# A change to a kernel

A Trainium2 kernel in Tile. Each change is traced through the code before it is run; then its result is given, and at the end why.

## The inputs

The reference program's inputs, by name, type and shape:

~~~text
x: float32 [625, 512]
src: int32 [20625]
dst: int32 [20625]
edge_type_4: int32 [20625]
edge_weight: float32 [20625]
L0_gnn_W_self: float32 [512, 512]
L0_gnn_b_self: float32 [512]
L0_gnn_W_rel: float32 [4, 512, 512]
L0_gnn_b_rel: float32 [4, 512]
L0_gnn_ln1_g: float32 [512]
L0_gnn_ln1_b: float32 [512]
L0_gnn_ln2_g: float32 [512]
L0_gnn_ln2_b: float32 [512]
L0_gnn_W_ffn1: float32 [512, 1024]
L0_gnn_b_ffn1: float32 [1024]
L0_gnn_W_ffn2: float32 [1024, 512]
L0_gnn_b_ffn2: float32 [512]
~~~

## The kernel

This version passes the check below. Parts that the changes do not touch are left out, as marked.

~~~python
from contextlib import ExitStack
import math
import concourse.bass as bass
import concourse.tile as tile
from concourse import mybir
from concourse.masks import make_identity
from concourse._compat import with_exitstack
F32 = mybir.dt.float32
F32R = mybir.dt.float32r
I32 = mybir.dt.int32
BF16 = mybir.dt.bfloat16
AF = mybir.ActivationFunctionType
ALU = mybir.AluOpType
P = 128
class EdgePlan:
    def __init__(self, n_nodes, n_tiles, n_free, nb):
        per_node = 1.0 + n_free / n_nodes
        def edge_of(node, sign):
            q = min(node, n_nodes) / n_nodes
            return node * per_node + sign * (4.0 * math.sqrt(n_free * q * (1.0 - q)) + 1.0)
        self.window = []
        for j in range(n_tiles):
# ... lines 23 to 30 left out
        self.blocks = [[b for b in range(nb) if lo < (b + 1) * P and hi > b * P] for lo, hi in self.window]
class Plan:
    class Op:
        pass
    def __init__(self, buffers):
        self.buffers, self.ops = dict(buffers), []
    def op(self, engine, us, fn, after=(), take=(), give=(), lag=0.08, rank=None, order=False):
        o = Plan.Op()
        o.engine, o.us, o.fn, o.take, o.give, o.lag, o.rank = engine, us, fn, list(take), list(give), lag, rank
        if engine == "PE":
            o.lag = max(lag, 0.25)
        o.after = [(a, a.us if order and a.engine == engine else a.us + (0.0 if a.engine == engine == "PE" else a.lag))
                   for a in after if a is not None]
        o.n, o.at, o.nexts = len(self.ops), None, []
        for a, _ in o.after:
            a.nexts.append(o)
        self.ops.append(o)
        return o
    def emit(self):
        for o in reversed(self.ops):
            o.tail = o.us + o.lag + max((b.tail for b in o.nexts), default=0.0)
        order = self.times()
        for o in order:
            if o.fn:
                o.fn()
    def times(self):
        left, order, t = list(self.ops), [], 0.0
# ... lines 58 to 88 left out
def gnn_layer(ctx, tc, x, edges, w_self, w_rel, w_ffn1, w_ffn2, rows_in, bf1_in, out, n_edges):
    nc = tc.nc
    N, D = out.shape
    R = w_rel.shape[0]
    F = w_ffn1.shape[1]
    NT = edges.shape[2]
    NB = -(-N // P)
    NP = NB * P
    KD = D // P
    KF = F // P
    EPS = 1e-5
    ep = EdgePlan(N, NT, n_edges - N, NB)
    plan = ep.blocks
    NC = R * NB
    HOTS = 4
    OUTER = (0, NB - 1)
    tiles_of = {b: [j for j in range(NT) if plan[j] == [b]] for b in OUTER}
    outer = [(b, tiles_of[b][0], len(tiles_of[b])) for b in OUTER]
    def window(b, j):
        return max(ep.window[j][0], b * P), min(ep.window[j][1], (b + 1) * P)
    PE, DVE, ACT = mybir.EngineType.PE, mybir.EngineType.DVE, mybir.EngineType.Activation
    const = ctx.enter_context(tc.tile_pool(name="const", bufs=1))
    work = ctx.enter_context(tc.tile_pool(name="work", bufs=2))
    dram = ctx.enter_context(tc.tile_pool(name="dram", bufs=1, space=bass.MemoryType.DRAM))
    ps = ctx.enter_context(tc.tile_pool(name="ps", bufs=4, space=bass.MemoryType.PSUM))
    ps_acc = ctx.enter_context(tc.tile_pool(name="ps_acc", bufs=3, space=bass.MemoryType.PSUM))
    ps_one = ctx.enter_context(tc.tile_pool(name="ps_one", bufs=1, space=bass.MemoryType.PSUM))
    early_stack = ctx.enter_context(ExitStack())
    early = early_stack.enter_context(tc.tile_pool(name="early", bufs=1))
    xs = const.tile([P, NB, D], F32, name="xs")
    brel_bc = early.tile([P, R * D], F32, name="brel_bc")
    rows = const.tile([P, 6 * D], F32, name="rows")
    ed = const.tile([P, 4, NT], I32, name="ed")
    ws_sb = const.tile([P, KD, D], F32, name="ws_sb")
    bf1 = const.tile([P, KF], F32, name="bf1")
    w1_sb = const.tile([P, KD, F], F32, name="w1_sb")
    w2_sb = const.tile([P, KF, D], F32, name="w2_sb")
    def load_x(b0, b1):
        nc.sync.dma_start(xs[:, b0:b1, :], x[b0 * P:b1 * P, :].rearrange("(b p) d -> p b d", p=P))
    def load_wr(r, ks=((0, KD),)):
        wr_sb.setdefault(r, None)
        if wr_sb[r] is None:
            wr_sb[r] = early.tile([P, KD, D], F32, tag="wr", name=f"wr_{r}", bufs=2)
        for k0, k1 in ks:
            nc.sync.dma_start(wr_sb[r][:, k0:k1, :],
                              w_rel[r, k0 * P:k1 * P, :].rearrange("(k p) n -> p k n", p=P))
    wr_sb = {}
    def load_rows(to, n0, n1):
        nc.sync.dma_start(to, bass.AP(tensor=rows_in.tensor, offset=rows_in.offset + n0,
                                      ap=[[0, P], [1, n1 - n0]]))
    load_x(0, 1)
# ... lines 140 to 144 left out
    load_rows(brel_bc[:, :D], 0, D)
    load_x(3, NB)
    nc.sync.dma_start(ed, edges)
    load_rows(brel_bc[:, D:], D, R * D)
    load_wr(1)
    load_rows(rows, R * D, (R + 6) * D)
    def later_loads(r):
        if r == 0:
            load_wr(2)
            nc.sync.dma_start(ws_sb, w_self.rearrange("(k p) n -> p k n", p=P))
            nc.sync.dma_start(bf1, bf1_in)
        if r == 1:
            load_wr(3)
            nc.sync.dma_start(w1_sb, w_ffn1.rearrange("(k p) f -> p k f", p=P))
        if r == 2:
            nc.sync.dma_start(w2_sb, w_ffn2.rearrange("(k p) n -> p k n", p=P))
    bself_bc, g1_bc, b1_bc, g2_bc, b2_bc, bf2_bc = (
        rows[:, i * D:(i + 1) * D] for i in range(6))
    zeros = const.tile([P, D], BF16, name="zeros")
    nc.vector.memset(zeros, 0.0)
    ident = const.tile([P, P], F32, name="ident")
    make_identity(nc, ident)
    ones = const.tile([P, 1], F32, name="ones")
    nc.vector.memset(ones, 1.0)
    gelu_of = const.tile([P, 1], F32, name="gelu_of")
    half = const.tile([P, 1], F32, name="half")
    nc.vector.memset(half, -0.5)
    rs_col = const.tile([P, 1], F32, name="rs_col")
    nc.vector.memset(rs_col, -8192.0)
    node_row = const.tile([P, NP], F32, name="node_row")
    nc.gpsimd.iota(node_row, pattern=[[1, NP]], base=0, channel_multiplier=0,
                   allow_small_or_imprecise_dtypes=True)
    def variance(in_, name):
        st = work.tile([P, 6], F32, tag="bn", name=f"st_{name}", bufs=HOTS)
        nc.vector.bn_stats(st, in_)
        return aggregate(st, name)
    def aggregate(st, name):
        mv = work.tile([P, 2], F32, tag="mv", name=f"mv_{name}", bufs=HOTS)
        nc.vector.bn_aggr(mv, st)
        t = work.tile([P, 3], F32, tag="rs", name=f"rs_{name}", bufs=HOTS)
        nc.vector.tensor_scalar(t[:, 0:1], mv[:, 1:2], EPS, None, op0=ALU.add)
        return mv[:, 0:1], t
    RS = -8192.0
    def rsqrt_pow(t, scale):
        v, y = t[:, 0:1], t[:, 1:2]
        nc.gpsimd.tensor_tensor(y, v, half, op=ALU.pow)
        if scale:
            nc.gpsimd.tensor_tensor(y, y, rs_col, op=ALU.mult)
        return y
    def turn(in_, name, n=KD):
        p = ps.tile([P, KD, P], F32, tag="ps", name=f"tp_{name}")
        for k in range(n):
            nc.tensor.transpose(p[:, k, :], in_[:, k * P:(k + 1) * P], ident)
        return p
    def transposed(dest, in_, i, name):
        n = dest.shape[1]
        nc.scalar.copy(dest[:, :, i * P:(i + 1) * P], turn(in_, name, n)[:, :n, :])
    z = const.tile([P, NB, D], F32, name="z")
    hT = const.tile([P, KD, NP], F32, tag="T", name="hT")
    def pre_norm(i, mean, t):
        rstd = rsqrt_pow(t, False)
        nb_ = work.tile([P, 1], F32, tag="nb", name=f"nb_{i}", bufs=4)
        nc.vector.tensor_scalar(nb_, mean, rstd, -1.0, op0=ALU.mult, op1=ALU.mult)
        for c in (slice(0, D // 2), slice(D // 2, D)) if i == 0 else (slice(0, D),):
            nc.scalar.activation(z[:, i, c], xs[:, i, c], AF.Relu, bias=nb_, scale=rstd)
    table = dram.tile([R * NP, D], F32, name="table")
    KEPT = 5
    kept = {}
    def table_rows(r, i, between=None):
        p = ps.tile([P, D], F32, tag="ps", name=f"pt_{r}_{i}")
        for k in range(KD):
            if k == KD // 2 and between:
                between()
            nc.tensor.matmul(p, hT[:, k, i * P:(i + 1) * P], wr_sb[r][:, k, :],
                             start=(k == 0), stop=(k == KD - 1))
        c = r * NB + i
        if c >= NC - KEPT:
            m = kept[c] = const.tile([P, D], F32, name=f"m_{c}")
        else:
            m = early.tile([P, D], F32, tag="msg", name=f"m_{c}", bufs=3)
        nc.vector.tensor_add(m, p, brel_bc[:, r * D:(r + 1) * D])
        row0 = r * NP + i * P
        nc.sync.dma_start(table[row0:row0 + P, :], m)
    def self_part(i):
        p = []
        def half_of(k0):
            if k0 == 0:
                p.append(ps.tile([P, D], F32, tag="ps", name=f"pz_{i}"))
            for k in range(k0, k0 + KD // 2):
                nc.tensor.matmul(p[0], hT[:, k, i * P:(i + 1) * P], ws_sb[:, k, :],
                                 start=(k == 0), stop=(k == KD - 1))
        def added():
            nc.vector.tensor_add(z[:, i, :], p[0], z[:, i, :])
        def keep():
            nc.sync.dma_start(z_kept[i * P:(i + 1) * P, :], z[:, i, :])
        return (lambda: half_of(0)), (lambda: half_of(KD // 2)), added, keep
    z_kept = dram.tile([NP, D], F32, name="z_kept")
    fl = const.tile([P, 3, NT], F32, name="fl")
    src_f, dst_f, typ_f = fl[:, 0, :], fl[:, 1, :], fl[:, 2, :]
    wgt = ed[:, 3, :].bitcast(F32)
    row_i = const.tile([P, NT], I32, name="row_i")
    n_out = const.tile([1, 1], I32, name="n_out")
    lim = early.tile([P, 4, NT], F32, name="lim")
# ... lines 248 to 251 left out
    def set_limits(a):
        j0 = 0
        for j in range(1, NT + 1):
            if j == NT or limits[j][a] != limits[j0][a]:
                nc.gpsimd.memset(lim[:, a, j0:j], float(limits[j0][a]))
                j0 = j
    def edge_columns():
        nc.vector.scalar_tensor_tensor(row_i, typ_f, float(NP), src_f, op0=ALU.mult, op1=ALU.add)
    def count_outside():
        nc.vector.tensor_tensor(lim[:, 0, :], dst_f, lim[:, 0, :], op=ALU.is_lt)
        nc.vector.tensor_tensor(lim[:, 1, :], dst_f, lim[:, 1, :], op=ALU.is_ge)
        nc.vector.tensor_scalar(lim[:, 3, :], lim[:, 2, :], float(ep.width), None, op0=ALU.is_ge)
        nc.vector.tensor_scalar(lim[:, 2, :], lim[:, 2, :], 0.0, None, op0=ALU.is_lt)
        cnt = const.tile([P, 1], F32, name="cnt")
        nc.vector.reduce_sum(cnt, lim.rearrange("p a t -> p (a t)"), axis=mybir.AxisListType.X)
        def total():
            pcnt = ps.tile([P, D], F32, tag="ps", name="pcnt")
            nc.tensor.matmul(pcnt[0:1, 0:1], cnt, ones, start=True, stop=True)
            nc.vector.tensor_copy(n_out, pcnt[0:1, 0:1])
        return total
    NE = sum(n for _, _, n in outer)
    GW = D // NC
    outer_tiles = [(b, j) for b, j0, n in outer for j in range(j0, j0 + n)]
    bank_of = []
    for b, j in outer_tiles:
        lo, hi = window(b, j)
        if not bank_of or bank_of[-1][0] != b or hi - bank_of[-1][1] > GW:
            bank_of.append([b, lo, hi])
        else:
            bank_of.append(bank_of[-1])
            bank_of[-1][2] = hi
    key = early.tile([P, 3, NE], F32, name="key")
    sums_w = {}
    key_row = early.tile([P, GW * NC], F32, name="key_row")
    nc.gpsimd.iota(key_row, pattern=[[1, GW * NC]], base=0, channel_multiplier=0,
                   allow_small_or_imprecise_dtypes=True)
    w2 = early.tile([P, 2, NE], F32R, name="w2")
    def outer_columns():
# ... lines 290 to 292 left out
        for b, j0, n in outer:
            to, at = slice(k, k + n), slice(j0, j0 + n)
            nc.vector.tensor_scalar(ki[:, 0, to], ed[:, 0, at], P - 1, None, op0=ALU.bitwise_and)
            nc.vector.tensor_scalar(ki[:, 1, to], ed[:, 0, at], 7, None, op0=ALU.logical_shift_right)
            nc.vector.tensor_scalar(key[:, 2, to], lim[:, 0, at], float(b * P), None, op0=ALU.max)
            nc.vector.tensor_sub(key[:, 2, to], dst_f[:, at], key[:, 2, to])
            nc.vector.tensor_copy(w2[:, 0, to], wgt[:, at])
# ... lines 300 to 311 left out
    def empty_bank(k):
        b, n0, n1 = bank_of[k]
        p, t = bank[-1], early.tile([P, D], F32, tag="sum", name=f"sum_{b}_{n0}", bufs=3)
        if b not in sums_w:
            sums_w[b] = const.tile([P, NC, P], F32, name=f"sums_w{b}")
# ... lines 317 to 333 left out
    def first_of_bank(k):
        return k == 0 or bank_of[k - 1] is not bank_of[k]
    def outer_hots(k0, n):
        oh = early.tile([P, 2, P], F32, tag="os", name=f"os_{k0}", bufs=2)
        ohw = early.tile([P, 2, 2, P], F32R, tag="ohw", name=f"ohw_{k0}", bufs=OH)
# ... lines 339 to 341 left out
        for k in range(k0, k0 + n):
# ... lines 343 to 349 left out
            ow = early.tile([P, GW * NC], F32R, tag="od", name=f"od_{k}", bufs=OD)
# ... lines 351 to 354 left out
    def outer_sums(k0, n, ohw, ows):
        for k, ow in zip(range(k0, k0 + n), ows):
# ... lines 357 to 359 left out
            if first_of_bank(k):
                bank.append(ps_acc.tile([P, D], F32, tag="acc", name=f"bank_{k}"))
# ... lines 362 to 368 left out
    rdeg = const.tile([P, NB], F32, name="rdeg")
    W = ep.width
    starts = early.tile([P, -(-NT // 8), 8], F32, name="starts")
    nc.gpsimd.iota(starts, pattern=[[ep.s8, -(-NT // 8)], [ep.s1, 8]], base=ep.base, channel_multiplier=0,
                   allow_small_or_imprecise_dtypes=True)
    dst_mod = const.tile([P, NT], F32, name="dst_mod")
    mod_i = early.tile([P, NT], I32, name="mod_i")
    def degree_columns():
        nc.vector.tensor_sub(lim[:, 2, :], dst_f, starts.rearrange("p a b -> p (a b)")[:, :NT])
        rel = early.tile([P, NT], BF16, name="rel")
        nc.vector.tensor_copy(rel, lim[:, 2, :])
        row_w = const.tile([P, W], BF16, name="row_w")
        nc.vector.tensor_copy(row_w, node_row[:, :W])
        w3 = const.tile([P, NT, 3], BF16, name="w3")
        rest = early.tile([P, NT], F32, name="rest")
# ... lines 384 to 390 left out
    def degree_hots(j0, nj, rel, row_w, w3):
        oc = work.tile([P, nj, W], BF16, tag="oc", name=f"oc_{j0}", bufs=HOTS)
        nc.vector.tensor_tensor(oc, rel[:, j0:j0 + nj].unsqueeze(2).to_broadcast([P, nj, W]),
                                row_w.unsqueeze(1).to_broadcast([P, nj, W]), op=ALU.is_equal)
        return j0, nj, oc, w3
    pdeg = {}
    def degree_sums(j0, nj, oc, w3):
        for j in range(j0, j0 + nj):
            s = ep.starts[j]
            lo, hi = max(s, 0), min(s + W, NP)
            for q in range(lo // D, (hi - 1) // D + 1):
                a, z_ = max(lo, q * D), min(hi, (q + 1) * D)
                if q not in pdeg:
                    pool, tag = (ps_one, "one") if q == 0 else (ps, "ps")
                    pdeg[q] = pool.tile([P, D], F32, tag=tag, name=f"pdeg_{q}")
                    nc.tensor.matmul(pdeg[q][:3, :], zeros[:, :3], zeros, start=True, stop=False)
                last = j == NT - 1 or ep.starts[j + 1] >= (q + 1) * D
                nc.tensor.matmul(pdeg[q][:3, a - q * D:z_ - q * D], w3[:, j, :], oc[:, j - j0, a - s:z_ - s],
                                 start=False, stop=last)
    dg = const.tile([3, NP], F32, name="dg")
    def degree_end():
        for q, p in pdeg.items():
            n = min(D, NP - q * D)
            nc.vector.tensor_copy(dg[:, q * D:q * D + n], p[:3, :n])
        def spread_rows():
            pr = ps.tile([P, D], F32, tag="ps", name="pr")
            for b in range(NB):
                nc.tensor.matmul(pr[:, b:b + 1], dg[:, b * P:(b + 1) * P], ones[:3, :], start=True, stop=True)
            nc.vector.tensor_scalar(rdeg, pr[:, :NB], 1.0, None, op0=ALU.max)
            nc.vector.reciprocal(rdeg, rdeg)
        return spread_rows
    def rsqrt_steps(box, first):
        def col(j):
            return box["t"][:, j:j + 1]
        def guess():
            v, y = col(0), col(1)
            nc.vector.tensor_scalar(y.bitcast(I32), v.bitcast(I32), 1, None, op0=ALU.logical_shift_right)
            nc.vector.tensor_scalar(y.bitcast(I32), y.bitcast(I32), -1.0, float(0x5F3759DF),
                                    op0=ALU.mult, op1=ALU.add)
        def improve(three):
            v, y, a = col(0), col(1), col(2)
            nc.vector.scalar_tensor_tensor(a, y, v, y, op0=ALU.mult, op1=ALU.mult)
            nc.vector.scalar_tensor_tensor(y, a, three, y, op0=ALU.subtract, op1=ALU.mult)
        return [("r0", "DVE", 0.36, guess, [first])] + [
            (f"r{i + 1}", "DVE", 0.40, lambda three=three: improve(three), [f"r{i}"])
            for i, three in enumerate((3.0, 12.0, 768.0))]
    def first_norm(zi, name, got, pool_pow=False):
        def stats_():
            got["st"] = work.tile([P, 6], F32, tag="bn", name=f"st_z{name}", bufs=HOTS)
            nc.vector.bn_stats(got["st"], zi)
        def mean_():
            got["mean"], got["t"] = aggregate(got["st"], f"z{name}")
        def centred():
            got["a"] = edge.tile([P, D], F32, tag="ow", name=f"za_{name}", bufs=OW)
            nc.vector.scalar_tensor_tensor(got["a"], zi, got["mean"], g1_bc, op0=ALU.subtract, op1=ALU.mult)
        def scaled():
            got["x1"] = edge.tile([P, D], F32, tag="ow", name=f"x1_{name}", bufs=OW)
            nc.vector.scalar_tensor_tensor(got["x1"], got["a"], got["t"][:, 1:2], b1_bc, op0=ALU.mult, op1=ALU.add)
        def bias():
            nc.vector.tensor_add(zi, got["x1"], bf2_bc)
        rs = [("r3", "POOL", 1.2, lambda: rsqrt_pow(got["t"], True), ["mean"])] if pool_pow else \
            rsqrt_steps(got, "mean")
        return [("st", "DVE", 0.68, stats_, []), ("mean", "DVE", 0.36, mean_, ["st"])] + rs + [
            ("a", "DVE", 0.70, centred, ["mean"]), ("x1", "DVE", 0.72, scaled, ["a", "r3"]),
            ("bias", "DVE", 0.66, bias, ["x1"])]
    def feed_forward(x1T_b, box, members, name, halves=False):
        H = 5 * D // 8
        nn = members[-1][0].stop
        pus = {}
        def up(f):
            pu = pus[f] = ps.tile([P, D], F32, tag="ps", name=f"pu_{name}_{f}")
            for k in range(KD):
                nc.tensor.matmul(pu[:, :nn], w1_sb[:, k, f * P:(f + 1) * P], x1T_b[:, k, :nn],
                                 start=(k == 0), stop=(k == KD - 1))
        def act(f):
            nc.scalar.activation(box["gT"][:, f, :nn], pus[f][:, :nn], AF.Gelu, bias=bf1[:, f:f + 1])
        def down(i):
            at, zi, xi, store = members[i]
            n = at.stop - at.start
            cols = [slice(0, H), slice(H, D)] if halves else [slice(0, D)]
            po, got = {}, {}
            def part(h, f0, f1):
                c = cols[h]
                w = c.stop - c.start
                if f0 == 0:
                    po[h] = ps.tile([P, D], F32, tag="ps", name=f"po_{name}_{i}_{h}")
                for f in range(f0, f1):
                    nc.tensor.matmul(po[h][:n, :w], box["gT"][:, f, at], w2_sb[:, f, c],
                                     start=(f == 0), stop=(f == KF - 1))
            def summed(h):
                c = cols[h]
                if h == 0:
                    got["y"] = edge.tile([P, D], F32, tag="ow", name=f"y_{name}_{i}", bufs=OW)
                    got["st"] = work.tile([P, 2, 6], F32, tag="bn", name=f"st_y{name}_{i}", bufs=HOTS)
                    if n < P:
                        nc.vector.tensor_copy(got["y"], zi)
                nc.vector.tensor_add(got["y"][:n, c], po[h][:n, :c.stop - c.start], zi[:n, c])
            def stats_(h):
                nc.vector.bn_stats(got["st"][:, h, :], got["y"][:, cols[h]])
            def mean_():
                got["mean"], got["t"] = aggregate(got["st"][:, :len(cols), :], f"y{name}_{i}")
            def centred():
                got["a"] = edge.tile([P, D], F32, tag="ow", name=f"ya_{name}_{i}", bufs=OW)
                nc.vector.scalar_tensor_tensor(got["a"], got["y"], got["mean"], g2_bc,
                                               op0=ALU.subtract, op1=ALU.mult)
            def scaled():
                for c in cols:
                    nc.vector.scalar_tensor_tensor(got["y"][:, c], got["a"][:, c], got["t"][:, 1:2], xi[:, c],
                                                   op0=ALU.mult, op1=ALU.add)
                    store(got["y"], c)
            n_f = 2 * len(cols)
            parts = [(h, f, f + n_f, n_f * 0.87 * (cols[h].stop - cols[h].start) / D, lambda h=h, f=f: part(h, f, f + n_f))
                     for h in range(len(cols)) for f in range(0, KF, n_f)]
            norm = []
            for h in range(len(cols)):
                w = (cols[h].stop - cols[h].start) / D
                norm.append((f"y{h}", "DVE", 0.66 * w + (0.5 if n < P else 0.0), lambda h=h: summed(h),
                             [f"po{h}", "z"] + ([f"y{h - 1}"] if h else [])))
                norm.append((f"st{h}", "DVE", 0.70 * w, lambda h=h: stats_(h), [f"y{h}"]))
            norm.append(("mean", "DVE", 0.36, mean_, [f"st{h}" for h in range(len(cols))]))
            norm += rsqrt_steps(got, "mean")
            norm.append(("a", "DVE", 0.70, centred, ["mean"]))
            norm.append(("scaled", "DVE", 0.72, scaled, ["a", "r3"]))
            norm.append(("stored", "SP", 0.0, None, ["scaled"]))
            return parts, norm
        return [(lambda f=f: up(f), lambda f=f: act(f)) for f in range(KF)], [down(i) for i in range(len(members))]
    def store_block(b, o, c):
        n = min(P, N - b * P)
        whole = n if n == P else n // 16 * 16
        nc.sync.dma_start(out[b * P:b * P + whole, c], o[:whole, c])
        if whole < n:
            nc.scalar.dma_start(out[b * P + whole:N, c], o[whole:n, c])
    DG = 27
    MS = 7
    OD = 7
    OH = 4
    WARM = 13
    HL = 6
    LO = 5
    OHS = 5
    OW = 6
    GT = 2
    GATHER = 1.35
    KEEP = 6.0
    LA = 5
    chunks = [(j0, min(DG, NT - j0)) for j0 in range(0, NT, DG)]
    groups, k = [], 0
    for _, _, n in outer:
        groups += [(k + a, min(2, n - a)) for a in range(0, n, 2)]
        k += n
    with tc.manual_schedule(engines={PE, DVE, ACT, mybir.EngineType.Pool}):
        stats = variance(xs[:, 0, :], "x0")
        def next_norm(i):
            nonlocal stats
            if i < NB:
                pre_norm(i, *stats)
            if i + 1 < NB:
                stats = variance(xs[:, i + 1, :], f"x{i + 1}")
        warm = ps_one.tile([P, D], F32, tag="one", name="warm")
        for _ in range(WARM):
            nc.tensor.matmul(warm, zeros[:, :P], zeros, start=True, stop=True)
        next_norm(0)
        hots, hots_1, made = [], [], 0
        for k in (0, 2):
            transposed(hT[:, k:k + 2], z[:, 0, k * P:(k + 2) * P], 0, f"h0_{k}")
        next_norm(1)
        set_limits(0)
        for r in range(R):
            for i in range(NB):
                def next_transposed():
                    transposed(hT, z[:, i + 1, :], i + 1, f"h{i + 1}")
                    next_norm(i + 2)
                table_rows(r, i, next_transposed if r == 0 and i + 1 < NB else None)
                while hots_1:
                    outer_sums(*hots_1.pop(0))
                if (r, i) == (0, 2):
                    outer_columns()
                for _ in range(2):
                    if (r, i) >= (0, 2) and groups:
                        hots_1.append(outer_hots(*groups.pop(0)))
                if (r, i) == (0, NB - 1):
                    set_limits(1)
                if (r, i) == (1, 0):
# ... lines 574 to 583 left out
                if hots and (r, i) > (2, 2):
                    degree_sums(*hots.pop(0))
                if r >= 2 and i > 0 and made < len(chunks):
                    hots.append(degree_hots(*chunks[made], *cols))
                    made += 1
                if (r, i) == (2, NB - 1):
                    total_outside = count_outside()
            later_loads(r)
# ... lines 592 to 595 left out
        spread_rows = degree_end()
    early_stack.close()
    edge = ctx.enter_context(tc.tile_pool(name="edge", bufs=3))
    x1T = const.tile([P, KD, NP], F32, tag="T", name="x1T")
    of_sum = {}
    for j in range(NT):
        if len(plan[j]) > 1 or plan[j][0] not in OUTER:
            of_sum.setdefault(tuple(plan[j]), []).append(j)
    order_of = sorted(of_sum, key=lambda bs: (not set(bs) & set(OUTER), -bs[0] if set(bs) & set(OUTER) else bs))
    inner = [b for b in range(NB) if b not in OUTER]
    together = [[OUTER[1]], [OUTER[0]]] + [[b] for b in inner]
    place = {b: i for i, b in enumerate(b for bs in together for b in bs)}
    G = 4
    todo = Plan(dict(ms=MS, hi=HL, lo=LO, oh=OHS, tr=LA, ps=4, acc=3, one=1, ow=2 * OW, gT=2 * GT))
    op = todo.op
    at_ = {}
    turned_down = op("PE", 0.3, lambda: at_.update(spread=spread_rows()), rank=(2, 0.5), take=["ps"])
    spread = op("DVE", 0.5, None, after=[turned_down], give=["ps"], rank=(0.6,))
    def read_outside():
        at_["outside"] = nc.values_load(n_out[0:1, 0:1], min_val=0, max_val=2 * P * NT)
    own = {}
    for n, b in enumerate((OUTER[1], inner[-1], OUTER[0], inner[0], inner[1])):
        first, second, added, kept_ = self_part(b)
        rank = (2, (0, 1, 3, 5, 6)[n])
        s = op("PE", 1.735, first, take=["ps"], rank=rank)
        s = op("PE", 1.735, second, after=[s], lag=0.25, rank=rank)
        s = op("DVE", 0.68, added, after=[s], give=["ps"], rank=(0.6,))
        own[b] = op("SP", 0.1, kept_, after=[s], lag=KEEP, rank=(0, 0))
    acc = {}
    adds = {b: [] for b in range(NB)}
    def gather(j, ms):
        ms[j] = edge.tile([P, D], F32, tag="ms", name=f"ms_{j}", bufs=MS)
        nc.gpsimd.indirect_dma_start(
            out=ms[j], out_offset=None, in_=table[:, :],
            in_offset=bass.IndirectOffsetOnAxis(ap=row_i[:, j:j + 1], axis=0))
    def high(j, ms, hi):
        hi[j] = edge.tile([P, D], F32R, tag="hi", name=f"hi_{j}", bufs=HL)
        nc.scalar.activation(hi[j], ms[j], AF.Copy, scale=wgt[:, j:j + 1])
    def low(j, ms, hi, lo):
        lo[j] = edge.tile([P, D], F32R, tag="lo", name=f"lo_{j}", bufs=LO)
        nc.vector.scalar_tensor_tensor(lo[j], ms[j], wgt[:, j:j + 1], hi[j].bitcast(F32),
                                       op0=ALU.mult, op1=ALU.subtract)
    def edge_hots(bs, j, ng, ohs):
        ohs[0] = edge.tile([P, G, P], F32R, tag="oh", name=f"oh_{j}", bufs=OHS)
        d, row = (dst_f, node_row[:, bs[0] * P:(bs[0] + 1) * P]) if len(bs) == 1 else (dst_mod, node_row[:, :P])
        nc.vector.tensor_tensor(
            ohs[0][:, :ng, :], d[:, j:j + ng].unsqueeze(2).to_broadcast([P, ng, P]),
            row.unsqueeze(1).to_broadcast([P, ng, P]), op=ALU.is_equal)
    def edge_sum(bs, j, k, ohs, hi, lo):
        tiles = of_sum[bs]
        if j == tiles[0]:
            acc[bs] = ps_acc.tile([P, D], F32, tag="acc", name=f"acc{bs[0]}_{len(bs)}")
        nc.tensor.matmul(acc[bs], ohs[0][:, k, :], hi[j], start=(j == tiles[0]), stop=False)
        nc.tensor.matmul(acc[bs], ohs[0][:, k, :], lo[j], start=False, stop=(j == tiles[-1]))
    def add_to(b, of, rows_):
        nc.vector.scalar_tensor_tensor(z[rows_, b, :], of()[rows_, :], rdeg[rows_, b:b + 1], z[rows_, b, :],
                                       op0=ALU.mult, op1=ALU.add)
    H = P // 2
    ms, hi, lo = {}, {}, {}
    g_last, n = None, 0
    for bs in order_of:
        tiles = of_sum[bs]
        m = None
        for k, j in enumerate(tiles):
            rank = (0, n)
            if k % G == 0:
                ng, ohs = min(G, len(tiles) - k), [None]
                hots_op = op("DVE", 0.17 * ng + 0.03, lambda bs=bs, j=j, ng=ng, ohs=ohs: edge_hots(bs, j, ng, ohs),
                             take=["oh"], rank=(0.5, n))
            g_last = op("POOL", GATHER, lambda j=j: gather(j, ms), after=[g_last], take=["ms"], lag=2.6, order=True,
                        rank=rank)
            h = op("ACT", 0.69, lambda j=j: high(j, ms, hi), after=[g_last], take=["hi"], rank=rank)
            l = op("DVE", 0.70, lambda j=j: low(j, ms, hi, lo), after=[h], take=["lo"], give=["ms"], rank=rank)
            end = j == tiles[-1]
            m = op("PE", 0.47, lambda bs=bs, j=j, k=k, ohs=ohs: edge_sum(bs, j, k % G, ohs, hi, lo),
                   after=[h, l, hots_op, m], take=["acc"] if k == 0 else [],
                   give=["hi", "lo"] + (["oh"] if end or k % G == G - 1 else []), lag=0.25, rank=rank)
            n += 1
        for q, b in enumerate(bs):
            half_ = slice(0, P) if len(bs) == 1 else slice(H, P) if q == 0 else slice(0, H)
            m = op("DVE", 0.72, lambda b=b, bs=bs, half_=half_: add_to(b, lambda: acc[bs], half_),
                   after=[m, spread, own[b]], give=["acc"] if b == bs[-1] else [], rank=(1, n))
            adds[b].append(m)
    def chunk_load(c, q):
        kept[c] = edge.tile([P, D], F32, tag="tr", name=f"tr_{c}_{q}", bufs=LA)
        nc.sync.dma_start(kept[c], table[c * P:(c + 1) * P, :])
    def chunk_sum(b, c, i):
        if i == 0:
            acc[b,] = ps_one.tile([P, D], F32, tag="one", name=f"acc{b}")
        nc.tensor.matmul(acc[b,], sums_w[b][:, c, :], kept[c], start=(i == 0), stop=(i == NC - 1))
    first_pass = list(range(NC - KEPT, NC)) + list(range(NC - KEPT))
    second_pass = first_pass[:-LA - 1:-1] + first_pass[:-LA]
    m = ld = None
    c_ready = {}
    for q, b in enumerate((OUTER[1], OUTER[0])):
        chunks_ = second_pass if q else first_pass
        for i, c in enumerate(chunks_):
            stays = c >= NC - KEPT
            again = i < LA if q else i >= NC - LA
            if not stays and not (q and again):
                ld = op("SP", 0.3, lambda c=c, q=q: chunk_load(c, q), after=[ld], take=["tr"], lag=4.5, order=True,
                        rank=(0, i))
                c_ready[c] = ld
            m = op("PE", 0.87, lambda b=b, c=c, i=i: chunk_sum(b, c, i), after=[m, c_ready.get(c)],
                   take=["one"] if i == 0 else [], give=[] if stays or (again and not q) else ["tr"], lag=0.25,
                   rank=(2, 2 + 2 * q + 0.01 * i))
            if (q, i) == (0, 8):
                t = op("PE", 0.1, lambda: total_outside(), after=[m], take=["ps"], give=["ps"], lag=2.0, rank=(2, 2.085))
            if (q, i) == (0, 16):
                op("PE", 0.1, read_outside, after=[t, m], rank=(2, 2.165))
        adds[b].append(op("DVE", 0.72, lambda b=b: add_to(b, lambda: acc[b,], slice(0, P)),
                          after=[m, spread, own[b]], give=["one"], rank=(1, n)))
    turned = {}
    sums_done = {}
    for b in range(NB):
        got, dep = {}, adds[b]
        steps = first_norm(z[:, b, :], b, got, pool_pow=(b == inner[-1]))
        made = {}
        for name, eng, us, fn, needs in steps:
            made[name] = op(eng, us, fn, after=[made[a] for a in needs] if needs else dep,
                            take=["ow"] * (2 if name in ("a", "x1") else 0),
                            give=["ow"] * {"x1": 2, "bias": 1}.get(name, 0), rank=None)
        p = [None]
        t = op("PE", 0.46, lambda got=got, p=p, b=b: p.__setitem__(0, turn(got["x1"], f"x1_{b}")),
               after=[made["x1"]], take=["ps"], give=["ow"], rank=(3,))
        turned[b] = op("ACT", 0.62, lambda p=p, b=b: nc.scalar.copy(x1T[:, :, place[b] * P:(place[b] + 1) * P], p[0]),
                       after=[t], give=["ps"], rank=None)
        sums_done[b] = made["bias"]
    d_last = None
    for blocks in together:
        members, n = [], 0
        last = blocks == together[-1]
        for b in blocks:
            nb_ = min(P, N - b * P)
            members.append((slice(n, n + nb_), z[:, b, :], xs[:, b, :], lambda o, c, b=b: store_block(b, o, c)))
            n += nb_
        at = place[blocks[0]] * P
        box = {}
        def new_gT(box=box, name=blocks[0]):
            box["gT"] = edge.tile([P, KF, P], F32, tag="gT", name=f"gT_{name}", bufs=GT)
        ups, downs = feed_forward(x1T[:, :, at:at + len(blocks) * P], box, members, blocks[0], halves=last)
        gel = []
        for f, (up, act) in enumerate(ups):
            d_last = op("PE", 1.66 if len(blocks) > 1 else 0.89,
                        (lambda up=up, new_gT=new_gT: (new_gT(), up())) if f == 0 else up,
                        after=[turned[b] for b in blocks] + [d_last], take=["ps"] + (["gT"] * 2 if f == 0 else []),
                        rank=None)
            gel.append(op("ACT", 0.46 if len(blocks) > 1 else 0.37, act, after=[d_last], give=["ps"], rank=None))
        for i, (parts, norm) in enumerate(downs):
            made, d = {}, None
            for h, f0, f1, us, fn in parts:
                d = op("PE", us, fn, after=gel[f0:f1] + [d], take=["ps"] if f0 == 0 else [],
                       give=["gT"] * (2 // len(downs)) if f1 == KF and h == parts[-1][0] else [], rank=None)
                made[f"po{h}"] = d
            made["z"] = sums_done[blocks[i]]
            for name, eng, us, fn, needs in norm:
                made[name] = op(eng, us, fn, after=[made[a] for a in needs],
                                take=["ow"] * (2 if name in ("y0", "a") else 0),
                                give=["ps"] if name[0] == "y" else ["ow"] * 4 if name == "stored" else [], rank=None)
    with tc.manual_schedule(engines={PE, DVE, ACT, mybir.EngineType.Pool, mybir.EngineType.SP}):
        todo.emit()
    with tc.If(at_["outside"] > 0):
        NG = N // NB
        dg = const.tile([P, NB], F32, name="dg_all")
        nc.vector.memset(dg, 0.0)
        nc.vector.memset(z, 0.0)
        with tc.For_i(0, NT, 1) as j:
            gi = const.tile([P, 1], I32, name="gi")
            nc.vector.tensor_copy(gi, row_i[:, bass.ds(j, 1)])
            gw = const.tile([P, 2], F32, name="gw")
            nc.vector.tensor_copy(gw[:, 0:1], dst_f[:, bass.ds(j, 1)])
            nc.vector.tensor_copy(gw[:, 1:2], wgt[:, bass.ds(j, 1)])
            gm = edge.tile([P, D], F32, tag="ow", name="gm", bufs=OW)
            nc.gpsimd.indirect_dma_start(
                out=gm, out_offset=None, in_=table[:, :],
                in_offset=bass.IndirectOffsetOnAxis(ap=gi[:, 0:1], axis=0))
            go = const.tile([P, NP], F32, tag="T", name="go")
            nc.vector.tensor_scalar(go, node_row, gw[:, 0:1], gw[:, 1:2],
                                    op0=ALU.is_equal, op1=ALU.mult)
            pd = ps.tile([P, D], F32, tag="ps", name="pd")
            for b in range(NB):
                pg = ps_one.tile([P, D], F32, tag="one", name=f"pg{b}")
                nc.tensor.matmul(pg[:NG], go[:, b * NG:(b + 1) * NG], gm, start=True, stop=True)
                nc.vector.tensor_add(z[:NG, b, :], z[:NG, b, :], pg[:NG])
                nc.tensor.matmul(pd[:NG, b:b + 1], go[:, b * NG:(b + 1) * NG], ones, start=True, stop=True)
            nc.vector.tensor_add(dg[:NG], dg[:NG], pd[:NG, :NB])
        nc.vector.tensor_scalar(dg, dg, 1.0, None, op0=ALU.max)
        nc.vector.reciprocal(dg, dg)
        with tc.For_i(0, NB, 1) as b:
            zb = edge.tile([P, D], F32, tag="ms", name="zb", bufs=MS)
            nc.sync.dma_start(zb, z_kept[bass.ds(b * NG, P), :])
            xb = edge.tile([P, D], F32, tag="ms", name="xb", bufs=MS)
            nc.sync.dma_start(xb, x[bass.ds(b * NG, P), :])
            nc.vector.tensor_add(xb, xb, b2_bc)
            rd = work.tile([P, 1], F32, tag="rd", name="rd")
            nc.vector.tensor_copy(rd, dg[:, bass.ds(b, 1)])
            ext = edge.tile([P, D], F32, tag="ms", name="ext", bufs=MS)
            nc.vector.tensor_copy(ext, z[:, bass.ds(b, 1), :].rearrange("p b d -> p (b d)"))
            nc.vector.scalar_tensor_tensor(zb, ext, rd, zb, op0=ALU.mult, op1=ALU.add)
            got = {}
            for _, _, _, step, _ in first_norm(zb, "again", got):
                step()
            x1T = const.tile([P, KD, NP], F32, tag="T", name="x1T_again")
            transposed(x1T, got["x1"], 0, "x1_again")
            box = {"gT": edge.tile([P, KF, P], F32, tag="gT", name="gT_again", bufs=GT)}
            ups, downs = feed_forward(
                x1T[:, :, :P], box,
                [(slice(0, P), zb, xb, lambda o, c: nc.sync.dma_start(out[bass.ds(b * NG, NG), :], o[:NG]))], "again")
            for up, act in ups:
                up()
                act()
            for parts, norm in downs:
                for *_, step in parts:
                    step()
# ... lines 810 to 812 left out
_WS = ["L0_gnn_W_self", "L0_gnn_W_rel", "L0_gnn_W_ffn1", "L0_gnn_W_ffn2"]
_ROWS = ["L0_gnn_b_rel", "L0_gnn_b_self", "L0_gnn_ln1_g", "L0_gnn_ln1_b", "L0_gnn_ln2_g",
         "L0_gnn_ln2_b", "L0_gnn_b_ffn2"]
_OUTS = [((625, 512), "float32")]
def kernel(**inputs):
# ... lines 818 to 825 left out
    def tiled(v, fill):
        v = _np.concatenate([v, _np.full(nt * P - n_edges, fill, v.dtype)])
        return v.reshape(nt, P).T
# ... lines 829 to 835 left out
    for name, v in [("x", x), ("edges", edges), *((k, a[k]) for k in _WS), ("rows", rows), ("bf1", bf1)]:
        arrays[f"in_{name}_dram"] = v
        args.append(nc.dram_tensor(f"in_{name}_dram", v.shape, mybir.dt.from_np(v.dtype), kind="ExternalInput").ap())
    for i, (shape, dtype) in enumerate(_OUTS):
        dt = mybir.dt.from_np(_np.dtype(dtype))
        args.append(nc.dram_tensor(f"out_{i}_dram", shape, dt, kind="ExternalOutput").ap())
# ... lines 842 to 846 left out
~~~

## The check

Each version is built for the chip and then run in the instruction-level simulator with its race detector on. The run must end, and the outputs must be finite and agree with the reference within bounds. A version can fail by a data race, a semaphore race, a deadlock, NaN or inf, wrong values, a read of memory that it has not written, or a refusal by the build. The simulator fills memory that was never written with NaN and refuses most reads of bytes that still belong to an earlier tile. Tile gives a tile its slot at its first write; tiles of one tag take their slots in the order in which the code first writes them, while other ready work may be reordered; a deadlock over slots is found when the kernel is built.

## Change 1, to the kernel above

~~~diff
--- before.py
+++ after.py
@@ -532,6 +532,7 @@
     GT = 2
     GATHER = 1.35
     KEEP = 6.0
+    SLACK = 1.2
     LA = 5
     chunks = [(j0, min(DG, NT - j0)) for j0 in range(0, NT, DG)]
     groups, k = [], 0
@@ -616,7 +617,7 @@
     own = {}
     for n, b in enumerate((OUTER[1], inner[-1], OUTER[0], inner[0], inner[1])):
         first, second, added, kept_ = self_part(b)
-        rank = (2, (0, 1, 3, 5, 6)[n])
+        rank = (2, (0, 1, 3, 4.085, 6)[n])
         s = op("PE", 1.735, first, take=["ps"], rank=rank)
         s = op("PE", 1.735, second, after=[s], lag=0.25, rank=rank)
         s = op("DVE", 0.68, added, after=[s], give=["ps"], rank=(0.6,))
@@ -665,7 +666,7 @@
             g_last = op("POOL", GATHER, lambda j=j: gather(j, ms), after=[g_last], take=["ms"], lag=2.6, order=True,
                         rank=rank)
             h = op("ACT", 0.69, lambda j=j: high(j, ms, hi), after=[g_last], take=["hi"], rank=rank)
-            l = op("DVE", 0.70, lambda j=j: low(j, ms, hi, lo), after=[h], take=["lo"], give=["ms"], rank=rank)
+            l = op("DVE", 0.70, lambda j=j: low(j, ms, hi, lo), after=[h], take=["lo"], give=["ms"], lag=SLACK, rank=rank)
             end = j == tiles[-1]
             m = op("PE", 0.47, lambda bs=bs, j=j, k=k, ohs=ohs: edge_sum(bs, j, k % G, ohs, hi, lo),
                    after=[h, l, hots_op, m], take=["acc"] if k == 0 else [],
@@ -693,7 +694,7 @@
             stays = c >= NC - KEPT
             again = i < LA if q else i >= NC - LA
             if not stays and not (q and again):
-                ld = op("SP", 0.3, lambda c=c, q=q: chunk_load(c, q), after=[ld], take=["tr"], lag=4.5, order=True,
+                ld = op("SP", 0.3, lambda c=c, q=q: chunk_load(c, q), after=[ld], take=["tr"], lag=5.5, order=True,
                         rank=(0, i))
                 c_ready[c] = ld
             m = op("PE", 0.87, lambda b=b, c=c, i=i: chunk_sum(b, c, i), after=[m, c_ready.get(c)],
@@ -717,7 +718,7 @@
                             give=["ow"] * {"x1": 2, "bias": 1}.get(name, 0), rank=None)
         p = [None]
         t = op("PE", 0.46, lambda got=got, p=p, b=b: p.__setitem__(0, turn(got["x1"], f"x1_{b}")),
-               after=[made["x1"]], take=["ps"], give=["ow"], rank=(3,))
+               after=[made["x1"]], take=["ps"], give=["ow"], rank=(1,))
         turned[b] = op("ACT", 0.62, lambda p=p, b=b: nc.scalar.copy(x1T[:, :, place[b] * P:(place[b] + 1) * P], p[0]),
                        after=[t], give=["ps"], rank=None)
         sums_done[b] = made["bias"]
~~~

### Trace

1. The diff in order.
 - `SLACK = 1.2` is a new Python constant.
 - `self_part` ranks: the fourth block, `inner[0]`, goes from 5 to 4.085. It touches `hT`, `ws_sb`, `z` and tag `ps`.
 - `low`: the planned lag goes from 0.08 to 1.2. It touches tags `lo`, `ms` and `hi`.
 - `chunk_load`: the planned lag goes from 4.5 to 5.5. It touches tag `tr`.
 - `turn` of x1: the rank goes from `(3,)` to `(1,)`. It touches tag `ps`, `x1T` through the following copy, and one `ow`.

2. No operand, shape or tile changes, so no hardware rule and no space total moves. Only the order in which `emit` calls `o.fn()` can change. The body of `times` is left out; the printed part gives each op an engine, a duration, readiness and a rank. In this code low numbers go first: edge work has `(0, n)` and background work has `(2, ...)`.

3. Does `SLACK` loosen a wait? `lag` only enters `o.after` as planned time. The semaphores come from Tile's own tracking of `lo[j]`. `edge_sum` still follows `h`, `l`, `hots_op` and `m`. This closes as a timing estimate.

4. Does the load lag break `kept[c]`? Loads are chained by `after=[ld], order=True`, and each chunk sum is after `c_ready.get(c)`. Pass one loads 15 chunks (20 minus `KEPT` 5). Pass two starts with the last `LA` = 5 chunks, still held in the five `tr` slots because `again and not q` gives nothing back. It then uses the five kept chunks and ten fresh loads. Load 6 takes a slot only after a sum gives one. The counts are unchanged, and this closes.

5. Does 4.085 put `inner[0]` in a wrong place? Second-pass sums have ranks 4.00 to 4.19, so this self part falls after trip 8. It needs one of four `ps` slots, given back by `added`. `own[b]` remains a dependency of `add_to`. `keep` is after `added`, and `first_norm` follows `adds[b]`, so z is stored before `bias` changes it in program order. This closes.

6. What else does the turn touch? Its copy writes `x1T`, declared `const.tile([P, KD, NP], F32, tag="T", name="x1T")`. `hT` has the same tag in a pool with `bufs=1`. So the first x1T copy needs the release of `hT`, and that needs every reader of `hT`. `half_of` reads `hT[:, k, i * P:(i + 1) * P]` in all five self parts, the last being `inner[1]` at rank `(2, 6)`.

7. Does a dependency keep all self parts ahead of the first turn? The turn is after `made["x1"]`, which goes back to `adds[b]`, whose ops need `own[b]` of the same block only. Nothing links the turn of `OUTER[1]` to the self part of `inner[1]`. Formerly `(3,)` ranked behind every `(2, ...)` op; now `(1,)` ranks ahead of them.

8. When is the first turn ready? `OUTER[1]` needs self part 0, its boundary tiles (sorted first in `order_of`) and pass one, ranks 2.00 to 2.19. PE work before that is about 2 × 3.47 + 20 × 0.87 = 24 us, plus edge sums. After it come the add and norm, roughly 5 us of DVE work. Still queued then are self part 2, twenty second-pass sums (17.4 us), `inner[0]` at 4.085 and `inner[1]` at 6. The turn is therefore expected amid the second pass, before `inner[1]`. Load stalls could pull self halves forward as gap filling, and the longer planned lag favours that; the unseen `times` decides how much.

9. Is that order only slow? The copy `nc.scalar.copy(x1T[...], p[0])` stands on ACT and waits for `hT`. `tc.manual_schedule` lists ACT and PE, so each issues its instructions in the written order, and later `high` ops stand behind the copy. PE has matmuls in program order; `edge_sum` of a later tile needs its `hi[j]`. With `HL=6` only a few tiles are ahead, and edge sums of rank 0 come between the turn and the self part of `inner[1]`. Then the copy waits for the self part, the self part stands behind an edge sum, the edge sum waits for `high`, and `high` stands behind the copy. The cycle closes. An `up` reading x1T placed before `inner[1]` closes it as well.

10. The plan's `buffers` have entries for ms, hi, lo, oh, tr, ps, acc, one, ow and gT, but none for tag `T`, so `take` and `give` do not prevent this.

11. Weighing: the other hunks only move estimates. The turn's rank removes the sole ordering between the last reader of `hT` and the first writer of `x1T`. A slot cycle found at the build is the likely result; the doubt is the left-out `times`, which may still place the self parts first.

Verdict before the run: it deadlocks (chance of passing: 27 in 100).

### Result

The version deadlocked.

~~~text
DeadlockException: Deadlock detected!
Tile x1T_1300 (needed by I-1863, InstTensorCopy from kernel.py::722) is waiting for a slot of tag 'T' of pool 'const' (bufs=1); all of that tag's slots are held by hT_114.
Tile ms_71_1924 (needed by I-1927, InstDMACopy from kernel.py::629) is waiting for a slot of tag 'ms' of pool 'edge' (bufs=7); all of that tag's slots are held by ms_64_1825, ms_65_1838, ms_66_1855, ms_67_1868, ms_68_1881, ms_69_1897, ms_70_1911.
Tile tr_8_1_1917 (needed by I-1918, InstDMACopy from kernel.py::682) is waiting for a slot of tag 'tr' of pool 'edge' (bufs=5); all of that tag's slots are held by tr_3_1_1765, tr_4_1_1780, tr_5_1_1874, tr_6_1_1890, tr_7_1_1904.
If the tiles on a line above must be live at the same time, raise bufs= for their tag or give some of them another tag.
  line 843, in kernel: with tile.TileContext(nc) as tc:
~~~

## Trying a fix

Steps 6 to 9 found this: x1T_1300, needed by the copy at line 722, waits for the single slot of tag 'T', held by hT_114. The full ms and tr tags are the queues behind it. Each turn needs dependencies on all five self parts.

~~~diff
--- before.py
+++ after.py
@@ -615,5 +615,5 @@
     def read_outside():
         at_["outside"] = nc.values_load(n_out[0:1, 0:1], min_val=0, max_val=2 * P * NT)
-    own = {}
+    own, hT_reads = {}, []
     for n, b in enumerate((OUTER[1], inner[-1], OUTER[0], inner[0], inner[1])):
         first, second, added, kept_ = self_part(b)
@@ -621,4 +621,5 @@
         s = op("PE", 1.735, first, take=["ps"], rank=rank)
         s = op("PE", 1.735, second, after=[s], lag=0.25, rank=rank)
+        hT_reads.append(s)
         s = op("DVE", 0.68, added, after=[s], give=["ps"], rank=(0.6,))
         own[b] = op("SP", 0.1, kept_, after=[s], lag=KEEP, rank=(0, 0))
@@ -719,5 +720,5 @@
         p = [None]
         t = op("PE", 0.46, lambda got=got, p=p, b=b: p.__setitem__(0, turn(got["x1"], f"x1_{b}")),
-               after=[made["x1"]], take=["ps"], give=["ow"], rank=(1,))
+               after=[made["x1"], *hT_reads], take=["ps"], give=["ow"], rank=(1,))
         turned[b] = op("ACT", 0.62, lambda p=p, b=b: nc.scalar.copy(x1T[:, :, place[b] * P:(place[b] + 1) * P], p[0]),
                        after=[t], give=["ps"], rank=None)
~~~

Every reader of hT is now emitted before the first turn, hence before the copy that claims tag 'T'. No self part depends on a turn, so no cycle is added. Delayed turns hold x1 tiles: at most four finished blocks occupy four of six ow slots, leaving two for the fifth norm. The half-slot counting of ow and the left-out times are the remaining risk, judged small because rank 3 delayed the turns likewise. Chance of passing: 85 in 100.

The patched version passed the check.

The run confirms that the added dependencies remove the slot deadlock; the patched version was not run on a chip. The patch cures the fault, since one `x1T` tile cannot share the slot with live `hT` reads. It gives up any turn before the last self part, and so part of what rank `(1,)` sought. That `times` honours `after` and the counts of `buffers` is not printed; the passing run supports it for this version only. The copies, not the turns, write tag `T`, so the turns themselves need not wait for the slot. Ordering only the copies would, however, leave turned tiles in `ps` slots, which the self parts also take. A separate tag, if space allows, was open too. No hunk was tested alone.

## Why change 1 failed

Two tiles that share the one slot of tag `T` cannot both be live: a slot is granted only when its holder is released, by the stated slot behaviour. Before the change, rank `(3,)` put the turns behind every `(2, ...)` self part. That was a preference in the plan, not a dependency.

On a chip. The build stops while the instructions are being ordered, so no program exists and nothing reaches a chip.

The trace in hindsight. The forecast was right, and the cause was reached. Steps 6, 7 and 10 decided it: shared tag, no dependency, `T` missing from `buffers`.

Step 11 is false: "the other hunks only move estimates". The second hunk changes an emission rank, 5 to 4.085, which is priority and not an estimate. Step 3 is also false where it says that `lag` only enters `o.after`: `emit` also adds it to the tail, in `o.tail = o.us + o.lag + max(...)`. Its conclusion stands, since a planned lag adds or removes no wait. Step 7 is false where it says that the ops of `adds[b]` go back to `own[b]` of the same block only. For tiles that span two blocks, `m` carries the first block's add into the second block's add, so the second also needs `own` of the first. For `OUTER[1]` that neighbour is `inner[-1]`, so its turn still has no dependency on the self part of `inner[1]`. The recounts in steps 4, 5 and 8 hold.

Steps 8 and 9 rested on the left-out `times` for where the turn falls. The message settles that the copy came before `hT` was released. It names neither the remaining reader nor which link of step 9 closed the cycle. The patched version shows that ordering the self parts ahead of the turns is enough; it does not tell those links apart.

To carry over. When a change can move a planned op ahead of others, check whether that op or any op that it makes ready first writes a tile whose slot is still held by another tile with unissued readers, and whether the plan counts that tag or has a dependency on those readers.
